# A change to a kernel

A Trainium2 kernel in Tile for eight cores. Each change is traced through the code before it is run; then its result is given, and at the end why.

## The inputs

From the reference program:

~~~python
kernel_name = 'mk_sandwich_d1_jaxref_r8_0d89ff'
~~~

The reference program's inputs, by name, type and shape, before any split over the cores:

~~~text
L0_attn_x: bfloat16 [16, 256, 128]
L0_attn_w_qkv: bfloat16 [128, 384]
L0_attn_w_out: bfloat16 [128, 128]
L0_attn_b_out: bfloat16 [128]
L0_ffn_ln1_w: bfloat16 [2, 128]
L0_ffn_ln1_b: bfloat16 [2, 128]
L0_ffn_ln2_w: bfloat16 [2, 128]
L0_ffn_ln2_b: bfloat16 [2, 128]
L0_ffn_wq: bfloat16 [2, 128, 128]
L0_ffn_wk: bfloat16 [2, 128, 128]
L0_ffn_wv: bfloat16 [2, 128, 128]
L0_ffn_wo: bfloat16 [2, 128, 128]
L0_ffn_bq: bfloat16 [2, 128]
L0_ffn_bk: bfloat16 [2, 128]
L0_ffn_bv: bfloat16 [2, 128]
L0_ffn_bo: bfloat16 [2, 128]
L0_ffn_gate_w: bfloat16 [2, 128, 8]
L0_ffn_gate_b: bfloat16 [2, 8]
L0_ffn_e_w1: bfloat16 [2, 8, 128, 512]
L0_ffn_e_b1: bfloat16 [2, 8, 512]
L0_ffn_e_w2: bfloat16 [2, 8, 512, 128]
L0_ffn_e_b2: bfloat16 [2, 8, 128]
~~~

## The kernel

This version passes the check below.

~~~python
import concourse.bass as bass
from concourse import mybir
ACT = mybir.ActivationFunctionType
ALU = mybir.AluOpType
AX = mybir.AxisListType
F32 = mybir.dt.float32
BF = mybir.dt.bfloat16
U32 = mybir.dt.uint32
ENG = mybir.EngineType
T = 256
D = 128
NE = 8
SCALE = 8.0 ** -0.5
SHIFT = 16.0
NEG = -30000.0
R_LO = 1e-36
R_HI = 1e30
RUN = {0: 256, 6: 480, 1: 512, 2: 704, 4: 864, 5: 960, 3: 1024}
NCOL = 1152
def input_shard_spec():
    return {"L0_attn_x": (("core_a", "core_b", "hbm"), None, None)}
def kernel(tc, ins, outs):
    nc = tc.nc
    out = outs[0]
    g = lambda n: ins["L0_ffn_" + n]
    with tc.sbuf_pool(name="const", bufs=1) as cp, \
         tc.sbuf_pool(name="work", bufs=2) as wp, \
         tc.sbuf_pool(name="res", bufs=1) as rp, \
         tc.psum_pool(name="psS", bufs=2) as psS, \
         tc.psum_pool(name="psP", bufs=1) as psP, \
         tc.psum_pool(name="psM", bufs=1) as psM:
        xb = []
        for s in range(2):
            t = cp.tile([128, 2, D], BF, name=f"xb{s}")
            (nc.sync, nc.scalar)[s].dma_start(out=t[:], in_=ins["L0_attn_x"][s].rearrange("(p b) d -> p b d", b=2))
            xb.append(t)
        def load(name, shape, src, dt=BF):
            t = cp.tile(shape, dt, name=name)
            nc.sync.dma_start(out=t[:], in_=src)
            return t
        wqkv = load("wqkv", [128, 384], ins["L0_attn_w_qkv"][:, :])
        brow = cp.tile([1, 3 * D + 16], BF, name="brow")
        nc.sync.dma_start(out=brow[:, 0:D], in_=ins["L0_attn_b_out"][:].unsqueeze(0))
        w_out = load("w_out", [128, D], ins["L0_attn_w_out"][:, :])
        rows = cp.tile([14, D], BF, name="rows")
        for i, n in enumerate(("ln1_w", "ln1_b", "ln2_w", "ln2_b", "bq", "bk", "bv")):
            nc.sync.dma_start(out=rows[2 * i:2 * i + 2, :], in_=g(n)[:, :])
        wl = {}
        for n in ("wq", "wk", "wv", "wo"):
            wl[n] = load(n, [128, 2, D], g(n)[:, :, :].rearrange("l d e -> d l e"))
        borow = load("borow", [1, 2 * D], g("bo")[:, :].rearrange("l d -> (l d)").unsqueeze(0))
        b1r = load("b1r", [16, 512], g("e_b1")[:, :, :].rearrange("l e f -> (l e) f"))
        gw = load("gw", [128, 2, NE], g("gate_w")[:, :, :].rearrange("l d e -> d l e"))
        nc.sync.dma_start(out=brow[:, 3 * D:], in_=g("gate_b")[:, :].rearrange("l d -> (l d)").unsqueeze(0))
        b2r = load("b2r", [1, 2, NE, D], g("e_b2")[:, :, :].unsqueeze(0))
        w1, w2 = [], []
        for l in range(2):
            a = cp.tile([128, NE, 512], BF, name=f"w1_{l}")
            b = cp.tile([128, NE, 4, D], BF, name=f"w2_{l}")
            for e0 in range(0, NE, 2):
                nc.sync.dma_start(out=a[:, e0:e0 + 2, :], in_=g("e_w1")[l, e0:e0 + 2].rearrange("e d f -> d e f"))
                nc.sync.dma_start(out=b[:, e0:e0 + 2], in_=g("e_w2")[l, e0:e0 + 2].rearrange("e (p c) d -> p e c d", c=4))
            w1.append(a)
            w2.append(b)
        ident = cp.tile([128, 128], BF, name="ident")
        nc.vector.memset(ident[:], 0.0)
        nc.gpsimd.affine_select(out=ident[:], in_=ident[:], pattern=[[-1, 128]], base=0,
                                channel_multiplier=1, compare_op=ALU.not_equal, fill=1.0)
        mhalf = cp.tile([128, 2], F32, name="mhalf")
        nc.vector.memset(mhalf[:], -0.5)
        cm1 = cp.tile([128, 32], BF, name="cm1")
        nc.vector.memset(cm1[:], 0.0)
        for q in range(4):
            v = cm1[32 * q:32 * q + 32]
            nc.gpsimd.affine_select(out=v, in_=v, pattern=[[1, 32]], base=0, channel_multiplier=-1,
                                    compare_op=ALU.is_ge, fill=NEG)
        ones = cp.tile([1, 128], BF, name="ones")
        nc.vector.memset(ones[:], 1.0)
        shiftc = cp.tile([128, 1], F32, name="shiftc")
        nc.vector.memset(shiftc[:], -SHIFT)
        def fold(name, n, view, axis):
            t = cp.tile([128, n], F32, name=name)
            nc.vector.tensor_reduce(t[:], view, axis=axis, op=ALU.add)
            return t
        jm = fold("jm", 4, ident[:].rearrange("p (g j f) -> p j g f", g=4, j=4), AX.XY)
        jmask = cp.tile([128, 8, 4, 32], BF, name="jmask")
        nc.vector.tensor_copy(jmask[:, 0], jm[:].unsqueeze(2).broadcast_to([128, 4, 32]))
        for n in (1, 2, 4):
            nc.vector.tensor_copy(jmask[:, n:2 * n], jmask[:, 0:n])
        rr = fold("rr", 32, ident[:].rearrange("p (q r) -> p r q", q=4), AX.X)
        ri = cp.tile([128, 4, 32], BF, name="ri")
        nc.vector.tensor_copy(ri[:], rr[:].unsqueeze(1).broadcast_to([128, 4, 32]))
        cm = cp.tile([128, 4, 32], BF, name="cm")
        nc.vector.tensor_copy(cm[:], cm1[:].unsqueeze(1).broadcast_to([128, 4, 32]))
        jr = fold("jr", 4, ident[:].rearrange("p (q r) -> p q r", q=4), AX.X)
        vblk = []
        for s in range(2):
            t = cp.tile([128, 32, 36], BF, name=f"vblk{s}")
            nc.vector.memset(t[:], 0.0)
            nc.vector.tensor_copy(t[:, :, 32:36], jr[:].unsqueeze(1).broadcast_to([128, 32, 4]))
            vblk.append(t[:].rearrange("p (i g) c -> p i g c", i=8))
        econ = cp.tile([128, 2], F32, name="econ")
        nc.vector.memset(econ[:], 2.718281828459045)
        onec = cp.tile([128, 1], BF, name="onec")
        nc.vector.memset(onec[:], 1.0)
        oner = cp.tile([1, 128], F32, name="oner")
        nc.vector.memset(oner[:], 1.0)
        iot = cp.tile([128, NE], F32, name="iot")
        nc.gpsimd.iota(iot[:], pattern=[[1, NE]], base=0, channel_multiplier=0, allow_small_or_imprecise_dtypes=True)
        rcall = cp.tile([128, 6, 32], F32, name="rcall")
        S_ = slice
        ppt = lambda shape, dt, name: psP.tile(shape, dt, name=name, tag="po", padded_shape=[128, 512] if len(shape) < 3 else [128, 2, 256])
        pmt = lambda shape, dt, name: psM.tile(shape, dt, name=name, tag="m")
        def moments(src, tag):
            st = wp.tile([128, 2, 6], F32, name="st", tag="st" + tag)
            mv = wp.tile([128, 2, 2], F32, name="mv", tag="mv" + tag)
            for b in range(2):
                nc.vector.bn_stats(st[:, b, :], src[:, b, :])
            for b in range(2):
                nc.vector.bn_aggr(mv[:, b, :], st[:, b, :])
            return mv
        def rsqrt(mv, tag, mul=1.0, add=1e-5):
            ve = wp.tile([128, 2], F32, name="ve", tag="ve" + tag)
            nc.vector.tensor_scalar(ve[:], mv[:, :, 1], mul, add, op0=ALU.mult, op1=ALU.add)
            rs = wp.tile([128, 2], F32, name="rs", tag="rs" + tag)
            nc.gpsimd.tensor_tensor(rs[:], ve[:], mhalf[:], op=ALU.pow)
            return rs
        def centered(src, mv, dt, tag):
            o = wp.tile([128, 2, D], dt, name="cen", tag="cen" + tag)
            for b in range(2):
                nc.vector.tensor_scalar(o[:, b, :], src[:, b, :], mv[:, b, 0:1], None, op0=ALU.subtract)
            return o
        def scaled(c, rs, tag):
            o = wp.tile([128, 2, D], BF, name="nrm", tag="nrm" + tag)
            for b in range(2):
                nc.vector.tensor_scalar(o[:, b, :], c[:, b, :], rs[:, b:b + 1], None, op0=ALU.mult)
            return o
        def transposed(xh, w, b, token_order, tag):
            p = pmt([128, 2, 128], BF, "pT")
            for k in range(2):
                nc.tensor.transpose(p[:, k, :], xh[:, k, :], ident[:])
            h = wp.tile([128, T], BF, name="hT", tag="hT" + tag)
            o = h[:].rearrange("d (p b) -> d b p", b=2) if token_order else h[:].rearrange("d (b p) -> d b p", b=2)
            if w is None:
                nc.vector.tensor_copy(o, p[:])
            else:
                nc.vector.tensor_scalar(o, p[:], w, b, op0=ALU.mult, op1=ALU.add)
            return h
        st8 = {}
        def keys_queries(s, hT, wq, wk, wv, bq, bk):
            pqk = pmt([128, 2, T], F32, "pqk")
            nc.tensor.matmul(pqk[:, 1, :], wk, hT[:], start=True, stop=True)
            nc.tensor.matmul(pqk[:, 0, :], wq, hT[:], start=True, stop=True)
            qT = wp.tile([128, T], BF, name="qT", tag=f"qT{s}")
            kT = wp.tile([128, T], BF, name="kT", tag=f"kT{s}")
            for o, p, c in ((kT, pqk[:, 1, :], bk), (qT, pqk[:, 0, :], bq)):
                if c is None:
                    nc.vector.tensor_copy(o[:], p)
                else:
                    nc.vector.tensor_scalar(o[:], p, c, None, op0=ALU.add)
            kb = wp.tile([128, 8, 4, 32], BF, name="kb", tag=f"kb{s}")
            kTb = kT[:].rearrange("d (i r) -> d i r", r=32).unsqueeze(2).broadcast_to([128, 8, 4, 32])
            for h in (S_(0, 4), S_(4, 8)):
                nc.vector.tensor_tensor(kb[:, h], kTb[:, h], jmask[:, h], op=ALU.mult)
            st8["qk", s] = qT, kb
            pv = pmt([128, 8, 32], F32, "pv")
            wvj = wv.rearrange("d (g j f) -> d j g f", j=4, f=8)
            for i in range(8):
                for j in range(4):
                    nc.tensor.matmul(pv[32 * j:32 * j + 32, i, :], hT[:, 32 * i:32 * i + 32], wvj[:, j],
                                     start=True, stop=True, skip_group_check=True)
            vc = wp.tile([128, 8, 4, 8], BF, name="vc", tag=f"vc{s}")
            nc.vector.tensor_copy(vc[:].rearrange("p i g f -> p (i g f)"), pv[:].rearrange("p i c -> p (i c)"))
            for j in range(4):
                r = S_(32 * j, 32 * j + 32)
                nc.gpsimd.tensor_copy(vblk[s][r, :, :, 8 * j:8 * j + 8], vc[r])
        def scores(s, q):
            qT, kb = st8["qk", s]
            r = S_(32 * q, 32 * q + 32)
            ps = psS.tile([128, 1536], F32, name="ps", tag="S")
            kbi = lambda i: kb[r, i].rearrange("p j r -> p (j r)")
            for h in (range(0, 4), range(4, 8)):
                nc.tensor.matmul(ps[:, 32 * h[0]:32 * h[0] + 128], ri[r].rearrange("p a b -> p (a b)"),
                                 cm[r].rearrange("p a b -> p (a b)"), start=True, stop=False, skip_group_check=True)
                for i in h:
                    nc.tensor.matmul(ps[:, 32 * i:32 * i + 32], kbi(i), qT[r, 32 * i:32 * i + 32],
                                     start=False, stop=True, skip_group_check=True)
                for i in h:
                    if i < 7:
                        n = T - 32 * (i + 1)
                        nc.tensor.matmul(ps[:, RUN[i]:RUN[i] + n], kbi(i), qT[r, 32 * (i + 1):T],
                                         start=True, stop=True, skip_group_check=True)
            return ps
        def probs(s, ps):
            pe = wp.tile([128, NCOL], BF, name="pe", tag="pe", bufs=4)
            nc.scalar.activation(pe[:], ps[:, 0:NCOL], ACT.Exp, bias=shiftc[:, 0:1], scale=SCALE)
            return pe
        def weighted(s, q, pe, po):
            for b in range(2):
                for i in range(4 * b + 4):
                    for c in range(4):
                        t = 4 * b + c
                        if t < i:
                            continue
                        k0 = 32 * i if t == i else RUN[i] + 32 * (t - i - 1)
                        nc.tensor.matmul(po[32 * c:32 * c + 32, b, q, :], pe[:, k0:k0 + 32], vblk[s][:, i, q, :],
                                         start=(i == 0), stop=(i == t), skip_group_check=True)
        def attend(s):
            ps = [scores(s, 0), scores(s, 1)]
            po = psP.tile([128, 2, 4, 36], F32, name="po", tag="po")
            for q in range(4):
                pe = probs(s, ps[q])
                if q < 2:
                    ps.append(scores(s, q + 2))
                weighted(s, q, pe, po)
            st8["po", s] = po
        def project(s, idx, wo, brow_ap):
            po = st8["po", s]
            rc = rcall[:, idx, :].rearrange("p (b g j) -> p b g j", b=2, g=4)
            nc.vector.reciprocal(rc, po[:, :, :, 32:36])
            o = wp.tile([128, 2, 4, 4, 8], BF, name="o", tag=f"o{s}")
            for b in range(2):
                nc.vector.tensor_tensor(o[:, b], po[:, b, :, 0:32].rearrange("p g (j f) -> p g j f", f=8),
                                        rc[:, b].unsqueeze(3).broadcast_to([128, 4, 4, 8]), op=ALU.mult)
            p = pmt([128, 2, 128], BF, "poT")
            for b in range(2):
                nc.tensor.transpose(p[:, b, :], o[:, b].rearrange("p g j f -> p (g j f)"), ident[:])
            oT = wp.tile([128, T], BF, name="oT", tag=f"oT{s}")
            nc.vector.tensor_copy(oT[:], p[:].rearrange("d b p -> d (b p)"))
            pj = pmt([128, 2, D], F32, "pj")
            for b in range(2):
                nc.tensor.matmul(pj[:, b, :], ones[:], brow_ap, start=True, stop=False)
                nc.tensor.matmul(pj[:, b, :], oT[:, b::2], wo, start=False, stop=True)
            return pj
        res = {}
        def first_pre(s):
            mv = moments(xb[s], f"x{s}")
            rs = rsqrt(mv, f"x{s}")
            xh = scaled(centered(xb[s], mv, BF, f"x{s}"), rs, f"x{s}")
            hT = transposed(xh, None, None, True, f"{s}")
            keys_queries(s, hT, wqkv[:, 0:128], wqkv[:, 128:256], wqkv[:, 256:384], None, None)
        def first_post(s):
            pj = project(s, s, w_out[:], brow[:, 0:D])
            mv = moments(pj, f"a{s}")
            rs = rsqrt(mv, f"a{s}")
            xs = rp.tile([128, 2, D], F32, name=f"xs_{s}")
            for b in range(2):
                nc.vector.scalar_tensor_tensor(xs[:, b, :], pj[:, b, :], rs[:, b:b + 1], xb[s][:, b, :],
                                               op0=ALU.mult, op1=ALU.add)
            mu = moments(xs, f"u{s}")
            rc = rsqrt(mu, f"v{s}", 1.0 + 1e-5, 1e-10)
            ru = rsqrt(mu, f"w{s}")
            xc = centered(xs, mu, F32, f"u{s}")
            xh = scaled(xc, rc, f"u{s}")
            u = rp.tile([128, 2, D], F32, name=f"u0_{s}")
            for b in range(2):
                nc.gpsimd.tensor_scalar(u[:, b, :], xc[:, b, :], ru[:, b:b + 1], None, op0=ALU.mult)
            off = wp.tile([128, 2], F32, name="off", tag=f"off{s}")
            nc.gpsimd.tensor_tensor(off[:], mv[:, :, 0], rs[:], op=ALU.mult)
            x1 = rp.tile([128, 2, D], F32, name=f"x1_{s}")
            for b in range(2):
                nc.gpsimd.tensor_scalar(x1[:, b, :], xs[:, b, :], off[:, b:b + 1], None, op0=ALU.subtract)
            res["x1", s], res["u", s], res["xh", s] = x1, u, xh
        def layer_pre(s, l):
            if l == 0:
                xh = res["xh", s]
            else:
                u = res["u", s]
                mv = moments(u, f"l{s}")
                rs = rsqrt(mv, f"l{s}")
                xh = scaled(centered(u, mv, BF, f"l{s}"), rs, f"l{s}")
            hT = transposed(xh, col("ln1_w", l), col("ln1_b", l), True, f"{s}")
            keys_queries(s, hT, wl["wq"][:, l, :], wl["wk"][:, l, :], wl["wv"][:, l, :], col("bq", l), col("bk", l))
        def layer_post(s, l):
            u = res["u", s]
            pj = project(s, 2 + 2 * l + s, wl["wo"][:, l, :], brow[:, D * (1 + l):D * (2 + l)])
            u2 = rp.tile([128, 2, D], F32, name=f"u{2 * l + 1}_{s}")
            nc.vector.tensor_tensor(u2[:], pj[:], u[:], op=ALU.add)
            res["u", s] = u2
        def pre_moe(s, l):
            u = res["u", s]
            mv = moments(u, f"l{s}")
            rs = rsqrt(mv, f"l{s}")
            xh = scaled(centered(u, mv, BF, f"l{s}"), rs, f"l{s}")
            hT = transposed(xh, col("ln2_w", l), col("ln2_b", l), False, f"m{s}")
            res["xh", s], res["hT", s] = xh, hT
        cols = cp.tile([128, 14], F32, name="cols")
        col = lambda n, l: cols[:, {"ln1_w": 0, "ln1_b": 2, "ln2_w": 4, "ln2_b": 6, "bq": 8, "bk": 10}[n] + l:][:, 0:1]
        b1t = cp.tile([128, 4, 2, NE], F32, name="b1t")
        gw32 = cp.tile([128, NE], F32, name="gw32")
        def prepare():
            pt = pmt([128, 64], BF, "pt")
            nc.tensor.transpose(pt[:, 0:14], rows[:], ident[0:14, 0:14])
            nc.vector.tensor_copy(cols[:], pt[:, 0:14])
            bvc = cp.tile([128, 2], BF, name="bvc")
            nc.vector.tensor_copy(bvc[:], pt[:, 12:14])
            pb = pmt([1, 2 * D], F32, "pb")
            for l in range(2):
                nc.tensor.matmul(pb[:, l * D:(l + 1) * D], bvc[:, l:l + 1], wl["wo"][:, l, :], start=True, stop=True)
            nc.vector.tensor_tensor(brow[0:1, D:3 * D], pb[:], borow[:], op=ALU.add)
            pt = pmt([128, 64], BF, "pt")
            for c in range(4):
                nc.tensor.transpose(pt[:, 16 * c:16 * c + 16], b1r[:, c::4], ident[0:16, 0:16])
            nc.vector.tensor_copy(b1t[:].rearrange("p c l e -> p (c l e)"), pt[:])
            nc.vector.tensor_copy(gw32[:], gw[:, 1, :])
        def token_gate(s):
            hT = res["hT", s]
            pg = pmt([128, 2, NE], F32, "pg")
            for b in range(2):
                nc.tensor.matmul(pg[:, b, :], hT[:, 128 * b:128 * b + 128], gw[:, 0, :], start=True, stop=False)
                nc.tensor.matmul(pg[:, b, :], ones[:], brow[:, 3 * D:3 * D + 8], start=False, stop=True)
            lg = wp.tile([128, 2, NE], F32, name="lg", tag="lg")
            nc.vector.tensor_copy(lg[:], pg[:])
            mx = wp.tile([128, 2, 8], F32, name="mx", tag="mx")
            ix = wp.tile([128, 2, 8], U32, name="ix", tag="ix")
            for b in range(2):
                nc.vector.max(mx[:, b, :], lg[:, b, :])
                nc.vector.max_index(ix[:, b, :], mx[:, b, :], lg[:, b, :])
            xf = wp.tile([128, 2, 2], F32, name="xf", tag="xf")
            nc.vector.tensor_copy(xf[:], ix[:, :, 0:2])
            ww = wp.tile([128, 2, 2], F32, name="ww", tag="ww")
            top2(ww[:, :, 0], ww[:, :, 1], mx[:, :, 0], mx[:, :, 1], 128, 2)
            cw = wp.tile([128, 2, NE], F32, name="cw", tag=f"cw{s}")
            t2 = wp.tile([128, 2, NE], F32, name="t2", tag="t2")
            for b in range(2):
                nc.vector.tensor_scalar(cw[:, b, :], iot[:], xf[:, b, 0:1], ww[:, b, 0:1],
                                        op0=ALU.is_equal, op1=ALU.mult)
                nc.vector.tensor_scalar(t2[:, b, :], iot[:], xf[:, b, 1:2], ww[:, b, 1:2],
                                        op0=ALU.is_equal, op1=ALU.mult)
            nc.vector.tensor_tensor(cw[:], cw[:], t2[:], op=ALU.add)
            res["cw", s] = cw
        def top2(wa, wb, va, vb_, p, n):
            d = wp.tile([p, n], F32, name="d", tag=f"d{p}")
            nc.vector.tensor_tensor(d[:], vb_, va, op=ALU.subtract)
            ex = wp.tile([p, n], F32, name="ex", tag=f"ex{p}")
            nc.gpsimd.tensor_tensor(ex[:], econ[0:p, 0:n], d[:], op=ALU.pow)
            dn = wp.tile([p, n], F32, name="dn", tag=f"dn{p}")
            nc.vector.tensor_scalar(dn[:], ex[:], 1.0, None, op0=ALU.add)
            nc.vector.reciprocal(wa, dn[:])
            nc.vector.tensor_tensor(wb, ex[:], wa, op=ALU.mult)
        def expert_up(s, w1e, bias):
            hT = res["hT", s]
            pu = psS.tile([128, 4, T], F32, name="pu", tag="S", padded_shape=[128, 6, T])
            gt = wp.tile([128, 4, T], BF, name="gt", tag="gt", bufs=3)
            for c in range(4):
                nc.tensor.matmul(pu[:, c, :], w1e(c), hT[:], start=True, stop=True)
                nc.scalar.activation(gt[:, c, :], pu[:, c, :], ACT.Gelu, bias=bias(c))
            return gt
        def expert_down(s, n, gt, w2e, b2e, weights):
            py = (pmt if n % 2 else ppt)([128, 2, D], F32, "py")
            for b in range(2):
                nc.tensor.matmul(py[:, b, :], ones[:], b2e, start=True, stop=False)
                for c in range(4):
                    nc.tensor.matmul(py[:, b, :], gt[:, c, 128 * b:128 * b + 128], w2e(c), start=False, stop=(c == 3))
            u = res["u", s]
            acc = wp.tile([128, 2, D], F32, name="acc", tag=f"acc{s}")
            for b in range(2):
                nc.vector.scalar_tensor_tensor(acc[:, b, :], py[:, b, :], weights(b), u[:, b, :],
                                               op0=ALU.mult, op1=ALU.add)
            res["u", s] = acc
        def pipelined(ups, downs):
            gts = [ups[0]()]
            for n, down in enumerate(downs):
                if n + 1 < len(ups):
                    gts.append(ups[n + 1]())
                down(n, gts[n])
        def token_up(s, e):
            return expert_up(s, lambda c: w1[0][:, e, c::4], lambda c: b1t[:, c, 0, e:e + 1])
        def token_down(s, e, n, gt):
            cw = res["cw", s]
            expert_down(s, n, gt, lambda c: w2[0][:, e, c, :], b2r[:, 0, e, :], lambda b: cw[:, b, e:e + 1])
        def seq_gate(s):
            xh = res["xh", s]
            pm = pmt([128, 1], F32, "pm")
            for b in range(2):
                nc.tensor.matmul(pm[:], xh[:, b, :], onec[:], start=(b == 0), stop=(b == 1))
            hm = wp.tile([128, 1], F32, name="hm", tag="hm")
            nc.vector.tensor_scalar(hm[:], pm[:], 1.0 / T, None, op0=ALU.mult)
            nc.vector.tensor_scalar(hm[:], hm[:], col("ln2_w", 1), col("ln2_b", 1), op0=ALU.mult, op1=ALU.add)
            pl = pmt([1, NE], F32, "pl")
            nc.tensor.matmul(pl[:], hm[:], gw32[:], start=True, stop=True)
            lg = wp.tile([1, NE], F32, name="slg", tag="slg")
            nc.vector.tensor_tensor(lg[:], pl[:], brow[0:1, 3 * D + 8:], op=ALU.add)
            mx = wp.tile([1, 8], F32, name="smx", tag="smx")
            ix = wp.tile([1, 8], U32, name="six", tag=f"six{s}")
            nc.vector.max(mx[:], lg[:])
            nc.vector.max_index(ix[:], mx[:], lg[:])
            regs = [nc.values_load(ix[0:1, k:k + 1], engines=[ENG.PE], min_val=0, max_val=NE - 1) for k in range(2)]
            pk = wp.tile([1, 18], F32, name="pk", tag="pk")
            top2(pk[:, 0:1], pk[:, 1:2], mx[:, 0:1], mx[:, 1:2], 1, 1)
            xf = wp.tile([1, 2], F32, name="sxf", tag="sxf")
            nc.vector.tensor_copy(xf[:], ix[:, 0:2])
            for k in range(2):
                nc.vector.tensor_scalar(pk[:, 2 + 8 * k:10 + 8 * k], iot[0:1, :], xf[:, k:k + 1], None, op0=ALU.is_equal)
            pp = pmt([128, 18], F32, "pp")
            nc.tensor.matmul(pp[:], oner[:], pk[:], start=True, stop=True)
            pks = wp.tile([128, 18], F32, name="pks", tag=f"pks{s}")
            nc.vector.tensor_copy(pks[:], pp[:])
            b1s = wp.tile([128, 2, 4], F32, name="b1s", tag=f"b1s{s}")
            tm = wp.tile([128, 4, NE], F32, name="tm", tag="tm")
            for k in range(2):
                nc.vector.tensor_tensor(tm[:], b1t[:, :, 1, :],
                                        pks[:, 2 + 8 * k:10 + 8 * k].unsqueeze(1).broadcast_to([128, 4, NE]), op=ALU.mult)
                nc.vector.tensor_reduce(b1s[:, k, :], tm[:], axis=AX.X, op=ALU.add)
            res["sg", s] = regs, pks, b1s
        def seq_up(s, k):
            regs, pks, b1s = res["sg", s]
            w1f = w1[1][:].rearrange("d e (p c) -> d c e p", c=4)
            return expert_up(s, lambda c: w1f[:, c, bass.ds(regs[k], 1), :].rearrange("d a p -> d (a p)"),
                             lambda c: b1s[:, k, c:c + 1])
        def seq_down(s, k, n, gt):
            regs, pks, b1s = res["sg", s]
            e = regs[k]
            expert_down(s, n, gt, lambda c: w2[1][:, bass.ds(e, 1), c, :].rearrange("p a d -> p (a d)"),
                        b2r[:, 1, bass.ds(e, 1), :].rearrange("p a d -> p (a d)"), lambda b: pks[:, k:k + 1])
        def final(s):
            u, x1 = res["u", s], res["x1", s]
            mv = moments(u, f"l{s}")
            rs = rsqrt(mv, f"l{s}")
            n = centered(u, mv, F32, f"a{s}")
            y = rp.tile([128, 2, D], BF, name=f"y{s}")
            for b in range(2):
                nc.vector.scalar_tensor_tensor(y[:, b, :], n[:, b, :], rs[:, b:b + 1], x1[:, b, :],
                                               op0=ALU.mult, op1=ALU.add)
            every = rp.tile([128, 8, 2 * D], BF, name=f"every{s}")
            with tc.collective(replica_groups=[list(range(8))], shared_outs=[every[:]], sems=1) as cc:
                (recv,) = cc.sems
                cc.remote_dma_broadcast_einops(every[:], y[:].rearrange("p b d -> p (b d)"), remote_sem=recv, repeat="R p f -> S p R f")
                cc.wait_inc(recv, 16, acquire=[every[:]])
            nc.sync.dma_start(out=out[:, :, :].rearrange("(r s) (p b) d -> s p r (b d)", s=2, b=2)[s], in_=every[:])
        first_pre(0)
        first_pre(1)
        attend(0)
        prepare()
        first_post(0)
        layer_pre(0, 0)
        attend(1)
        first_post(1)
        layer_pre(1, 0)
        attend(0)
        layer_post(0, 0)
        pre_moe(0, 0)
        token_gate(0)
        attend(1)
        layer_post(1, 0)
        pre_moe(1, 0)
        token_gate(1)
        todo = [(s, e) for s in range(2) for e in range(NE)]
        def down_then(s, e):
            def go(n, gt):
                token_down(s, e, n, gt)
                if s == 0 and e == NE - 1:
                    layer_pre(0, 1)
            return go
        pipelined([lambda s=s, e=e: token_up(s, e) for s, e in todo], [down_then(s, e) for s, e in todo])
        layer_pre(1, 1)
        attend(0)
        layer_post(0, 1)
        pre_moe(0, 1)
        seq_gate(0)
        attend(1)
        layer_post(1, 1)
        pre_moe(1, 1)
        seq_gate(1)
        for s in range(2):
            pipelined([lambda k=k: seq_up(s, k) for k in range(2)],
                      [lambda n, gt, k=k: seq_down(s, k, n, gt) for k in range(2)])
            final(s)
~~~

## The check

Each version is built for the chip and then run in the instruction-level simulator with its race detector on. The run must end, and the outputs must be finite and agree with the reference within bounds. A version can fail by a data race, a semaphore race, a deadlock, NaN or inf, wrong values, a read of memory that it has not written, or a refusal by the build. The simulator fills memory that was never written with NaN and refuses most reads of bytes that still belong to an earlier tile. Tile gives a tile its slot at its first write; tiles of one tag take their slots in the order in which the code first writes them, while other ready work may be reordered; a deadlock over slots is found when the kernel is built.

## Change 1, to the kernel above

~~~diff
--- before.py
+++ after.py
@@ -39,29 +39,37 @@
             nc.sync.dma_start(out=t[:], in_=src)
             return t
         wqkv = load("wqkv", [128, 384], ins["L0_attn_w_qkv"][:, :])
-        brow = cp.tile([1, 3 * D + 16], BF, name="brow")
-        nc.sync.dma_start(out=brow[:, 0:D], in_=ins["L0_attn_b_out"][:].unsqueeze(0))
-        w_out = load("w_out", [128, D], ins["L0_attn_w_out"][:, :])
         rows = cp.tile([14, D], BF, name="rows")
-        for i, n in enumerate(("ln1_w", "ln1_b", "ln2_w", "ln2_b", "bq", "bk", "bv")):
-            nc.sync.dma_start(out=rows[2 * i:2 * i + 2, :], in_=g(n)[:, :])
-        wl = {}
-        for n in ("wq", "wk", "wv", "wo"):
-            wl[n] = load(n, [128, 2, D], g(n)[:, :, :].rearrange("l d e -> d l e"))
-        borow = load("borow", [1, 2 * D], g("bo")[:, :].rearrange("l d -> (l d)").unsqueeze(0))
-        b1r = load("b1r", [16, 512], g("e_b1")[:, :, :].rearrange("l e f -> (l e) f"))
-        gw = load("gw", [128, 2, NE], g("gate_w")[:, :, :].rearrange("l d e -> d l e"))
-        nc.sync.dma_start(out=brow[:, 3 * D:], in_=g("gate_b")[:, :].rearrange("l d -> (l d)").unsqueeze(0))
-        b2r = load("b2r", [1, 2, NE, D], g("e_b2")[:, :, :].unsqueeze(0))
+        for i, n in enumerate(("ln1_w", "ln1_b", "ln2_w", "ln2_b", "bq", "bv")):
+            (nc.scalar if i % 2 else nc.sync).dma_start(out=rows[2 * i:2 * i + 2, :], in_=g(n)[:, :])
         w1, w2 = [], []
         for l in range(2):
-            a = cp.tile([128, NE, 512], BF, name=f"w1_{l}")
-            b = cp.tile([128, NE, 4, D], BF, name=f"w2_{l}")
+            w1.append(cp.tile([128, NE, 512], BF, name=f"w1_{l}"))
+            w2.append(cp.tile([128, NE, 4, D], BF, name=f"w2_{l}"))
+        def load_w1(l):
             for e0 in range(0, NE, 2):
-                nc.sync.dma_start(out=a[:, e0:e0 + 2, :], in_=g("e_w1")[l, e0:e0 + 2].rearrange("e d f -> d e f"))
-                nc.sync.dma_start(out=b[:, e0:e0 + 2], in_=g("e_w2")[l, e0:e0 + 2].rearrange("e (p c) d -> p e c d", c=4))
-            w1.append(a)
-            w2.append(b)
+                nc.sync.dma_start(out=w1[l][:, e0:e0 + 2, :], in_=g("e_w1")[l, e0:e0 + 2].rearrange("e d f -> d e f"))
+        def load_w2(l):
+            for e0 in range(0, NE, 2):
+                nc.sync.dma_start(out=w2[l][:, e0:e0 + 2], in_=g("e_w2")[l, e0:e0 + 2].rearrange("e (p c) d -> p e c d", c=4))
+        load_w1(0)
+        brow = cp.tile([1, 3, 2, D], BF, name="brow")
+        for k in range(2):
+            nc.sync.dma_start(out=brow[:, 0, k, :], in_=ins["L0_attn_b_out"][:].unsqueeze(0))
+        w_out = load("w_out", [128, D], ins["L0_attn_w_out"][:, :])
+        b1row = load("b1row", [1, NE, 512], g("e_b1")[0:1, :, :])
+        gw = load("gw", [128, 2, NE], g("gate_w")[:, :, :].rearrange("l d e -> d l e"))
+        gbrow = load("gbrow", [1, 2, NE], g("gate_b")[:, :].unsqueeze(0))
+        wl = cp.tile([128, 2, 4, D], BF, name="wl")
+        for i, n in enumerate(("wq", "wk", "wv", "wo")):
+            nc.sync.dma_start(out=wl[:, :, i, :], in_=g(n)[:, :, :].rearrange("l d e -> d l e"))
+        borow = load("borow", [1, 2, D], g("bo")[:, :].unsqueeze(0))
+        b2e = load("b2e", [NE, D], g("e_b2")[0, :, :])
+        load_w2(0)
+        b1r = load("b1r", [NE, 512], g("e_b1")[1, :, :])
+        b2r = load("b2r", [1, NE, D], g("e_b2")[1:2, :, :])
+        load_w1(1)
+        load_w2(1)
         ident = cp.tile([128, 128], BF, name="ident")
         nc.vector.memset(ident[:], 0.0)
         nc.gpsimd.affine_select(out=ident[:], in_=ident[:], pattern=[[-1, 128]], base=0,
@@ -78,27 +86,17 @@
         nc.vector.memset(ones[:], 1.0)
         shiftc = cp.tile([128, 1], F32, name="shiftc")
         nc.vector.memset(shiftc[:], -SHIFT)
+        identr = cp.tile([128, 128], BF, name="identr")
+        nc.gpsimd.affine_select(out=identr[:], in_=ident[:], pattern=[[0, 128]], base=-127,
+                                channel_multiplier=1, compare_op=ALU.not_equal, fill=-1.0)
+        nc.vector.memset(identr[:, 127:128], 0.0)
+        e127 = cp.tile([1, 128], BF, name="e127")
+        nc.vector.memset(e127[:], 0.0)
+        nc.vector.memset(e127[:, 127:128], 1.0)
         def fold(name, n, view, axis):
             t = cp.tile([128, n], F32, name=name)
             nc.vector.tensor_reduce(t[:], view, axis=axis, op=ALU.add)
             return t
-        jm = fold("jm", 4, ident[:].rearrange("p (g j f) -> p j g f", g=4, j=4), AX.XY)
-        jmask = cp.tile([128, 8, 4, 32], BF, name="jmask")
-        nc.vector.tensor_copy(jmask[:, 0], jm[:].unsqueeze(2).broadcast_to([128, 4, 32]))
-        for n in (1, 2, 4):
-            nc.vector.tensor_copy(jmask[:, n:2 * n], jmask[:, 0:n])
-        rr = fold("rr", 32, ident[:].rearrange("p (q r) -> p r q", q=4), AX.X)
-        ri = cp.tile([128, 4, 32], BF, name="ri")
-        nc.vector.tensor_copy(ri[:], rr[:].unsqueeze(1).broadcast_to([128, 4, 32]))
-        cm = cp.tile([128, 4, 32], BF, name="cm")
-        nc.vector.tensor_copy(cm[:], cm1[:].unsqueeze(1).broadcast_to([128, 4, 32]))
-        jr = fold("jr", 4, ident[:].rearrange("p (q r) -> p q r", q=4), AX.X)
-        vblk = []
-        for s in range(2):
-            t = cp.tile([128, 32, 36], BF, name=f"vblk{s}")
-            nc.vector.memset(t[:], 0.0)
-            nc.vector.tensor_copy(t[:, :, 32:36], jr[:].unsqueeze(1).broadcast_to([128, 32, 4]))
-            vblk.append(t[:].rearrange("p (i g) c -> p i g c", i=8))
         econ = cp.tile([128, 2], F32, name="econ")
         nc.vector.memset(econ[:], 2.718281828459045)
         onec = cp.tile([128, 1], BF, name="onec")
@@ -108,6 +106,26 @@
         iot = cp.tile([128, NE], F32, name="iot")
         nc.gpsimd.iota(iot[:], pattern=[[1, NE]], base=0, channel_multiplier=0, allow_small_or_imprecise_dtypes=True)
         rcall = cp.tile([128, 6, 32], F32, name="rcall")
+        jmask = cp.tile([128, 8, 4, 32], BF, name="jmask")
+        ri = cp.tile([128, 4, 32], BF, name="ri")
+        cm = cp.tile([128, 4, 32], BF, name="cm")
+        vblk_t = [cp.tile([128, 32, 36], BF, name=f"vblk{s}") for s in range(2)]
+        vblk = [t[:].rearrange("p (i g) c -> p i g c", i=8) for t in vblk_t]
+        hTm = [cp.tile([128, T], BF, name=f"hTm{s}") for s in range(2)]
+        def attention_constants():
+            jm = fold("jm", 4, ident[:].rearrange("p (g j f) -> p j g f", g=4, j=4), AX.XY)
+            nc.vector.tensor_copy(jmask[:, 0], jm[:].unsqueeze(2).broadcast_to([128, 4, 32]))
+            for n in (1, 2, 4):
+                nc.vector.tensor_copy(jmask[:, n:2 * n], jmask[:, 0:n])
+            rr = fold("rr", 32, ident[:].rearrange("p (q r) -> p r q", q=4), AX.X)
+            nc.vector.tensor_copy(ri[:], rr[:].unsqueeze(1).broadcast_to([128, 4, 32]))
+            nc.vector.tensor_copy(cm[:], cm1[:].unsqueeze(1).broadcast_to([128, 4, 32]))
+            jr = fold("jr", 4, ident[:].rearrange("p (q r) -> p q r", q=4), AX.X)
+            for t in vblk_t:
+                nc.vector.memset(t[:], 0.0)
+                nc.vector.tensor_copy(t[:, :, 32:36], jr[:].unsqueeze(1).broadcast_to([128, 32, 4]))
+            for t in hTm:
+                nc.vector.memset(t[96:128, :], 1.0)
         S_ = slice
         ppt = lambda shape, dt, name: psP.tile(shape, dt, name=name, tag="po", padded_shape=[128, 512] if len(shape) < 3 else [128, 2, 256])
         pmt = lambda shape, dt, name: psM.tile(shape, dt, name=name, tag="m")
@@ -135,29 +153,32 @@
             for b in range(2):
                 nc.vector.tensor_scalar(o[:, b, :], c[:, b, :], rs[:, b:b + 1], None, op0=ALU.mult)
             return o
-        def transposed(xh, w, b, token_order, tag):
-            p = pmt([128, 2, 128], BF, "pT")
+        def transposed(xh, tag, out=None, w=None, b=None):
+            p = pmt([128, T], BF, "pT")
             for k in range(2):
-                nc.tensor.transpose(p[:, k, :], xh[:, k, :], ident[:])
-            h = wp.tile([128, T], BF, name="hT", tag="hT" + tag)
-            o = h[:].rearrange("d (p b) -> d b p", b=2) if token_order else h[:].rearrange("d (b p) -> d b p", b=2)
+                nc.tensor.transpose(p[:, 128 * k:128 * k + 128], xh[:, k, :], ident[:])
+            h = wp.tile([128, T], BF, name="hT", tag="hT" + tag)[:] if out is None else out
             if w is None:
-                nc.vector.tensor_copy(o, p[:])
+                nc.vector.tensor_copy(h, p[0:h.shape[0], :])
             else:
-                nc.vector.tensor_scalar(o, p[:], w, b, op0=ALU.mult, op1=ALU.add)
+                nc.vector.tensor_scalar(h, p[:], w, b, op0=ALU.mult, op1=ALU.add)
             return h
         st8 = {}
-        def keys_queries(s, hT, wq, wk, wv, bq, bk):
+        def keys_queries(s, hT, wq, wk, wv, bq):
             pqk = pmt([128, 2, T], F32, "pqk")
-            nc.tensor.matmul(pqk[:, 1, :], wk, hT[:], start=True, stop=True)
-            nc.tensor.matmul(pqk[:, 0, :], wq, hT[:], start=True, stop=True)
+            nc.tensor.matmul(pqk[:, 1, :], wk, hT, start=True, stop=True)
+            nc.tensor.matmul(pqk[:, 0, :], wq, hT, start=True, stop=True)
+            ht = wp.tile([128, T], BF, name="ht", tag=f"ht{s}")
             qT = wp.tile([128, T], BF, name="qT", tag=f"qT{s}")
             kT = wp.tile([128, T], BF, name="kT", tag=f"kT{s}")
-            for o, p, c in ((kT, pqk[:, 1, :], bk), (qT, pqk[:, 0, :], bq)):
-                if c is None:
-                    nc.vector.tensor_copy(o[:], p)
-                else:
-                    nc.vector.tensor_scalar(o[:], p, c, None, op0=ALU.add)
+            order = lambda t: t[:].rearrange("d (p b) -> d b p", b=2)
+            pairs = lambda a: a.rearrange("d (b p) -> d b p", b=2)
+            nc.gpsimd.tensor_copy(order(ht), pairs(hT))
+            nc.vector.tensor_copy(order(kT), pairs(pqk[:, 1, :]))
+            if bq is None:
+                nc.scalar.copy(order(qT), pairs(pqk[:, 0, :]))
+            else:
+                nc.scalar.activation(order(qT), pairs(pqk[:, 0, :]), ACT.Identity, bias=bq)
             kb = wp.tile([128, 8, 4, 32], BF, name="kb", tag=f"kb{s}")
             kTb = kT[:].rearrange("d (i r) -> d i r", r=32).unsqueeze(2).broadcast_to([128, 8, 4, 32])
             for h in (S_(0, 4), S_(4, 8)):
@@ -167,7 +188,7 @@
             wvj = wv.rearrange("d (g j f) -> d j g f", j=4, f=8)
             for i in range(8):
                 for j in range(4):
-                    nc.tensor.matmul(pv[32 * j:32 * j + 32, i, :], hT[:, 32 * i:32 * i + 32], wvj[:, j],
+                    nc.tensor.matmul(pv[32 * j:32 * j + 32, i, :], ht[:, 32 * i:32 * i + 32], wvj[:, j],
                                      start=True, stop=True, skip_group_check=True)
             vc = wp.tile([128, 8, 4, 8], BF, name="vc", tag=f"vc{s}")
             nc.vector.tensor_copy(vc[:].rearrange("p i g f -> p (i g f)"), pv[:].rearrange("p i c -> p (i c)"))
@@ -180,8 +201,8 @@
             ps = psS.tile([128, 1536], F32, name="ps", tag="S")
             kbi = lambda i: kb[r, i].rearrange("p j r -> p (j r)")
             for h in (range(0, 4), range(4, 8)):
-                nc.tensor.matmul(ps[:, 32 * h[0]:32 * h[0] + 128], ri[r].rearrange("p a b -> p (a b)"),
-                                 cm[r].rearrange("p a b -> p (a b)"), start=True, stop=False, skip_group_check=True)
+                nc.tensor.matmul(ps[:, 32 * h[0]:32 * h[0] + 128], ri[:].rearrange("p a b -> p (a b)"),
+                                 cm[:].rearrange("p a b -> p (a b)"), start=True, stop=False, skip_group_check=True)
                 for i in h:
                     nc.tensor.matmul(ps[:, 32 * i:32 * i + 32], kbi(i), qT[r, 32 * i:32 * i + 32],
                                      start=False, stop=True, skip_group_check=True)
@@ -228,19 +249,21 @@
             oT = wp.tile([128, T], BF, name="oT", tag=f"oT{s}")
             nc.vector.tensor_copy(oT[:], p[:].rearrange("d b p -> d (b p)"))
             pj = pmt([128, 2, D], F32, "pj")
-            for b in range(2):
-                nc.tensor.matmul(pj[:, b, :], ones[:], brow_ap, start=True, stop=False)
-                nc.tensor.matmul(pj[:, b, :], oT[:, b::2], wo, start=False, stop=True)
+            nc.tensor.matmul(pj[:].rearrange("p b d -> p (b d)"), ones[:], brow_ap.rearrange("p b d -> p (b d)"),
+                             start=True, stop=False, skip_group_check=True)
+            for b in range(2):
+                nc.tensor.matmul(pj[:, b, :], oT[:, b::2], wo, start=False, stop=True, skip_group_check=True)
             return pj
         res = {}
         def first_pre(s):
             mv = moments(xb[s], f"x{s}")
             rs = rsqrt(mv, f"x{s}")
             xh = scaled(centered(xb[s], mv, BF, f"x{s}"), rs, f"x{s}")
-            hT = transposed(xh, None, None, True, f"{s}")
-            keys_queries(s, hT, wqkv[:, 0:128], wqkv[:, 128:256], wqkv[:, 256:384], None, None)
+            res["hx", s] = transposed(xh, f"{s}")
+        def first_qk(s):
+            keys_queries(s, res["hx", s], wqkv[:, 0:128], wqkv[:, 128:256], wqkv[:, 256:384], None)
         def first_post(s):
-            pj = project(s, s, w_out[:], brow[:, 0:D])
+            pj = project(s, s, w_out[:], brow[:, 0])
             mv = moments(pj, f"a{s}")
             rs = rsqrt(mv, f"a{s}")
             xs = rp.tile([128, 2, D], F32, name=f"xs_{s}")
@@ -269,11 +292,11 @@
                 mv = moments(u, f"l{s}")
                 rs = rsqrt(mv, f"l{s}")
                 xh = scaled(centered(u, mv, BF, f"l{s}"), rs, f"l{s}")
-            hT = transposed(xh, col("ln1_w", l), col("ln1_b", l), True, f"{s}")
-            keys_queries(s, hT, wl["wq"][:, l, :], wl["wk"][:, l, :], wl["wv"][:, l, :], col("bq", l), col("bk", l))
+            hT = transposed(xh, f"{s}")
+            keys_queries(s, hT, wf[:, l, 0, :], wf[:, l, 1, :], wf[:, l, 2, :], bqc[:, l:l + 1])
         def layer_post(s, l):
             u = res["u", s]
-            pj = project(s, 2 + 2 * l + s, wl["wo"][:, l, :], brow[:, D * (1 + l):D * (2 + l)])
+            pj = project(s, 2 + 2 * l + s, wl[:, l, 3, :], brow[:, 1 + l])
             u2 = rp.tile([128, 2, D], F32, name=f"u{2 * l + 1}_{s}")
             nc.vector.tensor_tensor(u2[:], pj[:], u[:], op=ALU.add)
             res["u", s] = u2
@@ -282,33 +305,70 @@
             mv = moments(u, f"l{s}")
             rs = rsqrt(mv, f"l{s}")
             xh = scaled(centered(u, mv, BF, f"l{s}"), rs, f"l{s}")
-            hT = transposed(xh, col("ln2_w", l), col("ln2_b", l), False, f"m{s}")
-            res["xh", s], res["hT", s] = xh, hT
+            if l == 0:
+                transposed(xh, "", out=hTm[s][0:127, :])
+                res["hT", s] = hTm[s][:]
+            else:
+                res["hT", s] = transposed(xh, f"m{s}", None, col("ln2_w", l), col("ln2_b", l))
+            res["xh", s] = xh
         cols = cp.tile([128, 14], F32, name="cols")
-        col = lambda n, l: cols[:, {"ln1_w": 0, "ln1_b": 2, "ln2_w": 4, "ln2_b": 6, "bq": 8, "bk": 10}[n] + l:][:, 0:1]
-        b1t = cp.tile([128, 4, 2, NE], F32, name="b1t")
+        col = lambda n, l: cols[:, {"ln1_w": 0, "ln1_b": 2, "ln2_w": 4, "ln2_b": 6, "bq": 8, "bv": 10}[n] + l:][:, 0:1]
+        colb = cp.tile([128, 14], BF, name="colb")
+        b1t = cp.tile([128, 4, NE], F32, name="b1t")
         gw32 = cp.tile([128, NE], F32, name="gw32")
+        wf = cp.tile([128, 2, 3, D], BF, name="wf")
+        bqc = cp.tile([128, 2], F32, name="bqc")
+        w1f = cp.tile([128, NE, 512], BF, name="w1f")
+        gwf = cp.tile([128, NE], BF, name="gwf")
+        def prepare_moe():
+            pt = pmt([128, 14], BF, "pt")
+            nc.tensor.transpose(pt[:, 0:12], rows[0:12, :], ident[0:12, 0:12])
+            nc.vector.tensor_copy(cols[:, 0:12], pt[:, 0:12])
+            nc.vector.tensor_copy(colb[:, 0:12], pt[:, 0:12])
+            m = cp.tile([128, 128], BF, name="mfold")
+            nc.vector.tensor_scalar(m[:], identr[:], col("ln2_w", 0), None, op0=ALU.mult)
+            nc.vector.tensor_copy(m[:, 127:128], colb[:, 6:7])
+            pg = pmt([128, NE], F32, "pgw")
+            nc.tensor.matmul(pg[:], m[:], gw[:, 0, :], start=True, stop=False)
+            nc.tensor.matmul(pg[:], e127[:], gbrow[:, 0, :], start=False, stop=True)
+            nc.vector.tensor_copy(gwf[:], pg[:])
+            for e0 in range(0, NE, 3):
+                pw = psS.tile([128, 3, 512], F32, name="pw", tag="S")
+                for e in range(e0, min(e0 + 3, NE)):
+                    nc.tensor.matmul(pw[:, e - e0, :], m[:], w1[0][:, e, :], start=True, stop=False)
+                    nc.tensor.matmul(pw[:, e - e0, :], e127[:], b1row[:, e, :], start=False, stop=True)
+                for e in range(e0, min(e0 + 3, NE)):
+                    if e % 3 == 2:
+                        nc.vector.tensor_copy(w1f[:, e, :], pw[:, e - e0, :])
+                    else:
+                        nc.scalar.copy(w1f[:, e, :], pw[:, e - e0, :])
         def prepare():
-            pt = pmt([128, 64], BF, "pt")
-            nc.tensor.transpose(pt[:, 0:14], rows[:], ident[0:14, 0:14])
-            nc.vector.tensor_copy(cols[:], pt[:, 0:14])
+            for l in range(2):
+                nc.vector.tensor_scalar(wf[:, l].rearrange("p a d -> p (a d)"), wl[:, l, 0:3, :].rearrange("p a d -> p (a d)"),
+                                        col("ln1_w", l), None, op0=ALU.mult)
+            pb = pmt([128, 4], F32, "pb")
+            for i in range(2):
+                for l in range(2):
+                    nc.tensor.matmul(pb[:, 2 * i + l:2 * i + l + 1], wl[:, l, 2 * i, :], colb[:, 2 + l:3 + l], start=True, stop=True)
+            nc.vector.tensor_tensor(bqc[:], pb[:, 0:2], cols[:, 8:10], op=ALU.add)
             bvc = cp.tile([128, 2], BF, name="bvc")
-            nc.vector.tensor_copy(bvc[:], pt[:, 12:14])
-            pb = pmt([1, 2 * D], F32, "pb")
+            nc.vector.tensor_tensor(bvc[:], pb[:, 2:4], cols[:, 10:12], op=ALU.add)
+            pb = pmt([1, 2, D], F32, "pb")
             for l in range(2):
-                nc.tensor.matmul(pb[:, l * D:(l + 1) * D], bvc[:, l:l + 1], wl["wo"][:, l, :], start=True, stop=True)
-            nc.vector.tensor_tensor(brow[0:1, D:3 * D], pb[:], borow[:], op=ALU.add)
-            pt = pmt([128, 64], BF, "pt")
+                nc.tensor.matmul(pb[:, l, :], bvc[:, l:l + 1], wl[:, l, 3, :], start=True, stop=True)
+            for l in range(2):
+                nc.vector.tensor_tensor(brow[:, 1 + l], pb[:, l, :].unsqueeze(1).broadcast_to([1, 2, D]),
+                                        borow[:, l, :].unsqueeze(1).broadcast_to([1, 2, D]), op=ALU.add)
+            pt = pmt([128, 4, NE], BF, "pt")
             for c in range(4):
-                nc.tensor.transpose(pt[:, 16 * c:16 * c + 16], b1r[:, c::4], ident[0:16, 0:16])
-            nc.vector.tensor_copy(b1t[:].rearrange("p c l e -> p (c l e)"), pt[:])
+                nc.tensor.transpose(pt[:, c, :], b1r[:, c::4], ident[0:NE, 0:NE])
+            nc.vector.tensor_copy(b1t[:], pt[:])
             nc.vector.tensor_copy(gw32[:], gw[:, 1, :])
         def token_gate(s):
             hT = res["hT", s]
             pg = pmt([128, 2, NE], F32, "pg")
             for b in range(2):
-                nc.tensor.matmul(pg[:, b, :], hT[:, 128 * b:128 * b + 128], gw[:, 0, :], start=True, stop=False)
-                nc.tensor.matmul(pg[:, b, :], ones[:], brow[:, 3 * D:3 * D + 8], start=False, stop=True)
+                nc.tensor.matmul(pg[:, b, :], hT[:, 128 * b:128 * b + 128], gwf[:], start=True, stop=True)
             lg = wp.tile([128, 2, NE], F32, name="lg", tag="lg")
             nc.vector.tensor_copy(lg[:], pg[:])
             mx = wp.tile([128, 2, 8], F32, name="mx", tag="mx")
@@ -328,7 +388,22 @@
                 nc.vector.tensor_scalar(t2[:, b, :], iot[:], xf[:, b, 1:2], ww[:, b, 1:2],
                                         op0=ALU.is_equal, op1=ALU.mult)
             nc.vector.tensor_tensor(cw[:], cw[:], t2[:], op=ALU.add)
-            res["cw", s] = cw
+            cwb = wp.tile([128, 2, NE], BF, name="cwb", tag="cwb")
+            nc.vector.tensor_copy(cwb[:], cw[:])
+            res["cw", s], res["cwb", s] = cw, cwb
+        def token_bias(s):
+            cwb, u = res["cwb", s], res["u", s]
+            pt = pmt([NE, 2, 128], BF, "pcw")
+            for b in range(2):
+                nc.tensor.transpose(pt[:, b, :], cwb[:, b, :], ident[:])
+            cwT = wp.tile([NE, 2, 128], BF, name="cwT", tag="cwT")
+            nc.vector.tensor_copy(cwT[:], pt[:])
+            pb = pmt([128, 2, D], F32, "pb2")
+            for b in range(2):
+                nc.tensor.matmul(pb[:, b, :], cwT[:, b, :], b2e[:], start=True, stop=True)
+            acc = wp.tile([128, 2, D], F32, name="acc", tag=f"acc{s}")
+            nc.vector.tensor_tensor(acc[:], pb[:], u[:], op=ALU.add)
+            res["u", s] = acc
         def top2(wa, wb, va, vb_, p, n):
             d = wp.tile([p, n], F32, name="d", tag=f"d{p}")
             nc.vector.tensor_tensor(d[:], vb_, va, op=ALU.subtract)
@@ -343,15 +418,21 @@
             pu = psS.tile([128, 4, T], F32, name="pu", tag="S", padded_shape=[128, 6, T])
             gt = wp.tile([128, 4, T], BF, name="gt", tag="gt", bufs=3)
             for c in range(4):
-                nc.tensor.matmul(pu[:, c, :], w1e(c), hT[:], start=True, stop=True)
-                nc.scalar.activation(gt[:, c, :], pu[:, c, :], ACT.Gelu, bias=bias(c))
+                nc.tensor.matmul(pu[:, c, :], w1e(c), hT, start=True, stop=True)
+            if bias is None:
+                nc.scalar.activation(gt[:], pu[:], ACT.Gelu)
+            else:
+                for c in range(4):
+                    nc.scalar.activation(gt[:, c, :], pu[:, c, :], ACT.Gelu, bias=bias(c))
             return gt
-        def expert_down(s, n, gt, w2e, b2e, weights):
+        def expert_down(s, n, gt, w2e, b2, weights):
             py = (pmt if n % 2 else ppt)([128, 2, D], F32, "py")
             for b in range(2):
-                nc.tensor.matmul(py[:, b, :], ones[:], b2e, start=True, stop=False)
                 for c in range(4):
-                    nc.tensor.matmul(py[:, b, :], gt[:, c, 128 * b:128 * b + 128], w2e(c), start=False, stop=(c == 3))
+                    nc.tensor.matmul(py[:, b, :], gt[:, c, 128 * b:128 * b + 128], w2e(c), start=(c == 0),
+                                     stop=(c == 3 and b2 is None))
+                if b2 is not None:
+                    nc.tensor.matmul(py[:, b, :], ones[:], b2, start=False, stop=True)
             u = res["u", s]
             acc = wp.tile([128, 2, D], F32, name="acc", tag=f"acc{s}")
             for b in range(2):
@@ -365,10 +446,10 @@
                     gts.append(ups[n + 1]())
                 down(n, gts[n])
         def token_up(s, e):
-            return expert_up(s, lambda c: w1[0][:, e, c::4], lambda c: b1t[:, c, 0, e:e + 1])
+            return expert_up(s, lambda c: w1f[:, e, c::4], None)
         def token_down(s, e, n, gt):
             cw = res["cw", s]
-            expert_down(s, n, gt, lambda c: w2[0][:, e, c, :], b2r[:, 0, e, :], lambda b: cw[:, b, e:e + 1])
+            expert_down(s, n, gt, lambda c: w2[0][:, e, c, :], None, lambda b: cw[:, b, e:e + 1])
         def seq_gate(s):
             xh = res["xh", s]
             pm = pmt([128, 1], F32, "pm")
@@ -380,7 +461,7 @@
             pl = pmt([1, NE], F32, "pl")
             nc.tensor.matmul(pl[:], hm[:], gw32[:], start=True, stop=True)
             lg = wp.tile([1, NE], F32, name="slg", tag="slg")
-            nc.vector.tensor_tensor(lg[:], pl[:], brow[0:1, 3 * D + 8:], op=ALU.add)
+            nc.vector.tensor_tensor(lg[:], pl[:], gbrow[:, 1, :], op=ALU.add)
             mx = wp.tile([1, 8], F32, name="smx", tag="smx")
             ix = wp.tile([1, 8], U32, name="six", tag=f"six{s}")
             nc.vector.max(mx[:], lg[:])
@@ -399,20 +480,20 @@
             b1s = wp.tile([128, 2, 4], F32, name="b1s", tag=f"b1s{s}")
             tm = wp.tile([128, 4, NE], F32, name="tm", tag="tm")
             for k in range(2):
-                nc.vector.tensor_tensor(tm[:], b1t[:, :, 1, :],
+                nc.vector.tensor_tensor(tm[:], b1t[:],
                                         pks[:, 2 + 8 * k:10 + 8 * k].unsqueeze(1).broadcast_to([128, 4, NE]), op=ALU.mult)
                 nc.vector.tensor_reduce(b1s[:, k, :], tm[:], axis=AX.X, op=ALU.add)
             res["sg", s] = regs, pks, b1s
         def seq_up(s, k):
             regs, pks, b1s = res["sg", s]
-            w1f = w1[1][:].rearrange("d e (p c) -> d c e p", c=4)
-            return expert_up(s, lambda c: w1f[:, c, bass.ds(regs[k], 1), :].rearrange("d a p -> d (a p)"),
+            w1c = w1[1][:].rearrange("d e (p c) -> d c e p", c=4)
+            return expert_up(s, lambda c: w1c[:, c, bass.ds(regs[k], 1), :].rearrange("d a p -> d (a p)"),
                              lambda c: b1s[:, k, c:c + 1])
         def seq_down(s, k, n, gt):
             regs, pks, b1s = res["sg", s]
             e = regs[k]
             expert_down(s, n, gt, lambda c: w2[1][:, bass.ds(e, 1), c, :].rearrange("p a d -> p (a d)"),
-                        b2r[:, 1, bass.ds(e, 1), :].rearrange("p a d -> p (a d)"), lambda b: pks[:, k:k + 1])
+                        b2r[:, bass.ds(e, 1), :].rearrange("p a d -> p (a d)"), lambda b: pks[:, k:k + 1])
         def final(s):
             u, x1 = res["u", s], res["x1", s]
             mv = moments(u, f"l{s}")
@@ -429,7 +510,11 @@
                 cc.wait_inc(recv, 16, acquire=[every[:]])
             nc.sync.dma_start(out=out[:, :, :].rearrange("(r s) (p b) d -> s p r (b d)", s=2, b=2)[s], in_=every[:])
         first_pre(0)
+        attention_constants()
+        first_qk(0)
         first_pre(1)
+        first_qk(1)
+        prepare_moe()
         attend(0)
         prepare()
         first_post(0)
@@ -448,6 +533,8 @@
         todo = [(s, e) for s in range(2) for e in range(NE)]
         def down_then(s, e):
             def go(n, gt):
+                if e == 4:
+                    token_bias(s)
                 token_down(s, e, n, gt)
                 if s == 0 and e == NE - 1:
                     layer_pre(0, 1)
~~~

### Trace

1. Hunks in order.
- Loads: `brow` becomes [1,3,2,D]; `rows` gets 12 of 14 rows (no "bk"); `wl` is one [128,2,4,D] tile; new `b1row`, `gbrow`, `b2e`; `b1r`, `b2r` keep layer 1 only; expert loads are split.
- Constants: new `identr`, `e127`, `hTm`; the attention constants move into a function.
- `transposed` returns an AP in (b p) order; `keys_queries` reorders with `ht`, drops bk, and puts q on ScalarE.
- `scores`: the mask matmul contracts 128 partitions.
- `project`: one bias matmul over [128,256].
- `pre_moe`, `prepare_moe`, `prepare`: ln weights folded into `wf`, `w1f`, `gwf`, `bqc`; `pw` uses tag "S".
- `token_gate`, `token_bias`, `expert_up`, `expert_down`: biases moved, one Gelu over four chunks.
- Sequence gate and expert: renamed reads. Call order at the end.

2. Are all moved names written before they are read? `rows[0:12]` covers six pairs (i = 0..5, last slice 10:12), and the transpose reads `rows[0:12, :]` only. `cols[:, 0:12]` and `colb[:, 0:12]` are written; the highest read is `cols[:, 10:12]`. The "bv" index 10 matches i=5. `brow[:, 0, k, :]` comes by DMA for k=0,1, and `brow[:, 1 + l]` from `prepare()`, which precedes every `layer_post`. `gbrow[:, 1, :]` replaces the old tail of `brow`. `wl["wo"]` survives nowhere: both readers use `wl[:, l, 3, :]`. Columns 12 and 13 of `cols` stay unwritten and unread.

3. Does `identr` hold what the fold needs? The select value is p-127; only partition 127 fails not_equal and gets -1. Column 127 is then zeroed. After scaling by ln2_w per partition and setting column 127 to ln2_b, output row j<127 of `m.T @ W` is w_j W[j] - w_127 W[127]. Row 127 is the sum of b_k W[k], and `e127` adds the bias there. The moving `hTm` has normalized features 0..126 and 1.0 in row 127. Since normalized features sum to zero, feature 127 is minus the rest. The algebra holds, up to bf16 rounding of `xh`: 127 errors of about 0.001 sum to roughly 0.01, times one weight row. That is small for the experts; a near tie in the gate could flip a token, which the printed lines cannot exclude.

4. `hTm` writes: `nc.vector.memset(t[96:128, :], 1.0)`, then the copy into `[0:127, :]` from `p[0:127]`. Rows 96..126 are overwritten, row 127 keeps 1.0. Both are VectorE and Tile orders the overlap. All 128 partitions are therefore written before the first matmul.

5. PSUM of `prepare_moe`. `pw` is [128,3,512] F32, 6 KiB, the same three banks as `ps` [128,1536]. Trips: e0=0 writes e=0,1,2; e0=3 writes 3,4,5; e0=6 writes 6,7, leaving the third bank unwritten and unread. Each matmul fills one bank exactly (512 fp32). Bank 2 goes to VectorE, banks 0 and 1 to ScalarE, so the evacuations touch different banks. With two slots, the third `pw` needs the first's copies, which depend on earlier matmuls only; `attend(0)` comes afterwards. The cycle of waits suspected here does not form. PSUM stays at 6+1+1 banks.

6. Does the K=128 mask break the scores? `ri[p,m]` is 1 where p%32 = m%32, and all four blocks of `cm` are equal, so the sum is four masks: 0 or -120000. Scaled by 0.354 that is about -42000, and exp gives 0. Kept entries stay 0. Next, kb[r] (32 rows) accumulates with start=False in the same bank. Could two row tiles collide? The Trainium skill's PSUM page warns of different row tiles of one tiling mode. Here the first matmul occupies all rows, including those of group q, and the TensorE page states that matmuls complete in program order. The bits set by the mask matmul are still set for columns 0..127; the i=0..3 adds precede the RUN matmuls that clear bank 0.

7. Token order in `keys_queries`. `xh[p,b]` is token 2p+b; `hT` column 128b+p. `order(t)` writes index 2p+b from `pairs`, for `ht`, `kT` and `qT` alike. `ht` is a GpSimd SBUF-to-SBUF copy, which is legal. VectorE and ScalarE both read the one bank of `pqk`; Tile serializes two engines on a bank of one tensor. Dropping bk and ln1_b·wk adds a constant per query, which cancels in the softmax ratio. `bqc` is `wq.T ln1_b + bq` from pb columns 0:2; `bvc` uses columns 2:4, from `wl[:, l, 2, :]`, which is wv. The index is right.

8. `project`: the bias matmul starts all 256 columns of one bank, then two start=False adds on halves accumulate. No later start clears the bits inside the group.

9. `token_bias` at e == 4. `cwb[:, b, :]` [128,8] transposes to [8,128]; `cwT` times `b2e` [8,128] is the sum of cw·b2. It is called once per s, at n=4 and n=12, both before a `ppt` trip, while it uses tag "m". The `acc{s}` chain with two buffers: each new tile reads only its predecessor, so the older slot is free. `cwb` allocates two tiles in two slots. `b2r` is no longer added for layer 0, so the bias enters once.

10. `expert_up`: one activation over [128,4,256] F32 crosses two banks; `probs` already spans 1152 columns, and the Trainium skill's advanced page says one instruction may read several banks. `w1f[:, e, c::4]` pairs with w2's "(p c)", and b1 is folded on the same f columns. `hT` is an AP on both paths: `hTm[s][:]` and the return of `transposed`. `seq_up` renames its own view to `w1c`, leaving `w1f` unshadowed.

11. Constants: `attention_constants()` runs before `first_qk(0)`, which first reads `jmask` and writes vblk; vblk's memset precedes those writes. `b1t` is filled in `prepare()` from `pt` [128,4,8], four 16-byte pieces. SBUF growth is about 8 KiB for `w1f`, 8 for `b1row` and a few for the rest, against a const pool of about 52 KiB before the change.

12. Weighing: no race, unwritten read or cyclic wait came out of the steps. The riskiest new access is the 128-row moving operand `hTm`, closed by the 1.0 memset plus the 127-row copy. What remains is the rounding of the zero-sum fold at the gate, and the mixed row sizes in `scores`. The forecast is that the version passes.

Verdict before the run: it passes the check (chance of passing: 82 in 100).

### Result

The version passed the check.

## Why change 1 passed

A near version read memory that it had not written, or went out of bounds:

~~~text
concourse.bass_interp.WorkerFailure: Worker process crashed during simulation: 1 (exit code 1), 2 (exit code 1), 3 (exit code 1), 4 (exit code 1), 5 (exit code 1), 6 (exit code 1), 7 (exit code 1), 8 (exit code 1)
Worker 1 raised RuntimeError: Attempt to read data for sbuf tensor jmask_211 (id: 36) accessed memory that's uninitialized
(The other workers' errors are in this exception's `raised`, and on stderr.)
~~~

From that version to this one:

~~~diff
--- before.py
+++ after.py
@@ -260,6 +260,7 @@
             rs = rsqrt(mv, f"x{s}")
             xh = scaled(centered(xb[s], mv, BF, f"x{s}"), rs, f"x{s}")
-            hT = transposed(xh, f"{s}")
-            keys_queries(s, hT, wqkv[:, 0:128], wqkv[:, 128:256], wqkv[:, 256:384], None)
+            res["hx", s] = transposed(xh, f"{s}")
+        def first_qk(s):
+            keys_queries(s, res["hx", s], wqkv[:, 0:128], wqkv[:, 128:256], wqkv[:, 256:384], None)
         def first_post(s):
             pj = project(s, s, w_out[:], brow[:, 0])
@@ -511,5 +512,7 @@
         first_pre(0)
         attention_constants()
+        first_qk(0)
         first_pre(1)
+        first_qk(1)
         prepare_moe()
         attend(0)
~~~

The change moves the filling of `jmask`, `ri`, `cm` and both vblk tiles out of straight-line code into `attention_constants()`, so the place of the call now decides whether they are written before they are read. The first reader of `jmask` is `keys_queries`, in `nc.vector.tensor_tensor(kb[:, h], kTb[:, h], jmask[:, h], op=ALU.mult)`.

This version splits the old `first_pre` in two. `first_pre(0)` ends at `res["hx", s] = transposed(xh, f"{s}")`, `attention_constants()` comes next, and only then does `first_qk(0)` call `keys_queries`. The writes to `jmask` are thus issued before its read, and Tile, which takes dependencies from the accesses in code order, makes the read wait for them.

In the near version `first_pre(0)` still called `keys_queries` itself, ahead of `attention_constants()`. Its run stopped with "sbuf tensor jmask_211 (id: 36) accessed memory that's uninitialized", the tile of that multiply. The rule, no read of bytes not yet written, comes from the check and the message. The same order protects vblk: its memset precedes the copies of `vc` into it; had it come later, it would have erased them (not run).

The trace in hindsight. Step 11 decided it: "`attention_constants()` runs before `first_qk(0)`, which first reads `jmask`". That order is what the near version lacked, though the trace named `hTm` as the riskiest access.

Step 9: "`cwb` allocates two tiles in two slots" holds (bufs=2, one tile per stream). Step 6: "about -42000" recounts: 4 × -30000 × 0.35355 is about -42400.

Step 3 left a near tie in the gate open; the pass shows only that the outputs stay within the bounds for these inputs in the simulator. Step 6's worry over matmuls of different row counts in one bank is settled for the simulator only; for the chip it stays open, since the in-order completion that the Trainium skill's TensorE page states does not keep two row tiles out of one bank at the same time, and no case of a 128-row matmul next to a 32-row one is given.

To carry over. When a change moves the filling of constant tiles from straight-line code into a function, find the first reader of each tile and check that the call stands before it in code order.
